# A change to a kernel

A Trainium2 kernel in raw Bass for eight cores. Each change is traced through the code before it is run; then its result is given, and at the end why.

## The inputs

From the reference program:

~~~python
kernel_name = 'mk_recurrent_d2_jaxref_r8_0f5d6e'
~~~

The reference program's inputs, by name, type and shape, before any split over the cores:

~~~text
L0_attn_x: float32 [2, 1024, 128]
L0_attn_w_qkv: float32 [384, 128]
L0_attn_w_out: float32 [128, 128]
L0_attn_b_out: float32 [128]
L0_ffn_gamma1: float32 [128]
L0_ffn_Wq: float32 [128, 128]
L0_ffn_bq: float32 [128]
L0_ffn_Wdown: float32 [128, 64]
L0_ffn_bdown: float32 [64]
L0_ffn_Wup: float32 [64, 256]
L0_ffn_bup: float32 [256]
L0_ffn_Wo: float32 [128, 128]
L0_ffn_bo: float32 [128]
L0_ffn_gamma2: float32 [128]
L0_ffn_Wg: float32 [128, 8]
L0_ffn_bg: float32 [8]
L0_ffn_We: float32 [8, 128, 128]
L1_attn_Wq: float32 [128, 128]
L1_attn_Aq: float32 [128, 8]
L1_attn_Bq: float32 [8, 128]
L1_attn_Wk: float32 [128, 128]
L1_attn_Ak: float32 [128, 8]
L1_attn_Bk: float32 [8, 128]
L1_attn_Wv: float32 [128, 128]
L1_attn_Av: float32 [128, 8]
L1_attn_Bv: float32 [8, 128]
L1_attn_Wp: float32 [128, 128]
L1_ffn_ln1_g: float32 [128]
L1_ffn_ln1_b: float32 [128]
L1_ffn_w1: float32 [512, 128]
L1_ffn_b1: float32 [512]
L1_ffn_ln2_g: float32 [512]
L1_ffn_ln2_b: float32 [512]
L1_ffn_w2: float32 [128, 512]
L1_ffn_b2: float32 [128]
~~~

## The kernel

This version passes the check below. Parts that the changes do not touch are left out, as marked.

~~~python
import concourse.bass as bass
from concourse import mybir
from contextlib import ExitStack
F32 = mybir.dt.float32
BF16 = mybir.dt.bfloat16
ALU = mybir.AluOpType
ACT = mybir.ActivationFunctionType
AX = mybir.AxisListType
NCORES = 8
B, N, D, H = 2, 1024, 128, 16
HD = D // H
P = 128
NT = N // P
PIECES = 2
QT = PIECES
TP = NT // PIECES
W = TP * P
SHARE = NCORES // B
L = 64
E = 8
HID = 512
HC = HID // P
R = 8
QUAD = 4
NQ = H // QUAD
OUT = HD + 1
BANK = 512
LIN = BANK // (D + H)
PARTS = 3
BLOCK = PARTS * HD
ROW_ALIBI = PARTS * BLOCK
ROW_MAX = ROW_ALIBI + PARTS
ROWS = ROW_MAX + 2 * PARTS
# ... lines 34 to 40 stand in the diff
LN_EPS = 1e-5
RMS_EPS = 1e-6
LOWEST = -3.0e38
ROUND = 1.5 * 2 ** 23
A_IDENT, A_LIN, A_WQ, A_MASK, A_PICK = 0, P, P + 3 * D, P + 4 * D, P + 4 * D + H
A_V = A_PICK + QUAD * OUT
V_G1, V_G2, V_BO, V_LN1G, V_LN1B, V_LN2G, V_LN2B = 0, 1, 2, 3, 4, 5, 5 + HC
V_COLS = 5 + 2 * HC
# ... lines 49 to 53 left out
M_IDENT, M_KQ, M_QK = 0, P, P + MASKED
M_COLS = M_QK + W
BIAS_ROWS = 32 * (PARTS - 1) + 1
def need(eng, sem, n):
    if n > 0:
        eng.wait_ge(sem, n)
def mixer_kernel(nc, a, out):
    with ExitStack() as c:
        def sb(name, shape, dt=F32):
            return c.enter_context(nc.sbuf_tensor(name, shape, dt))
# ... lines 64 to 73 left out
        cols = w_a[:, A_V:A_V + V_COLS]
# ... lines 75 to 84 left out
        pick = w_a[:, A_PICK:A_PICK + QUAD * OUT]
        masks = sb("masks", [P, M_COLS], BF16)
        ident_bf = masks[:, M_IDENT:M_IDENT + P]
        mask_kq = masks[:, M_KQ:M_KQ + MASKED]
        mask_qk = masks[:, M_QK:M_QK + W]
# ... lines 90 to 116 left out
        prod = sb("prod", [P, 2, 2, H * H * HD])
# ... lines 118 to 136 left out
        y_sb = sb("y_sb", [P, QT, D])
        gy = sb("gy", [P, QT, D])
        sgy = sb("sgy", [P, QT, D])
# ... lines 140 to 142 left out
        vr1 = sb("vr1", [P, QT])
        rln1 = sb("rln1", [P, QT])
        parts_q = sb("parts_q", [P, PARTS, QT * P], BF16)
        parts_k = sb("parts_k", [P, PIECES, PARTS, W], BF16)
        b_qkv = sb("b_qkv", [P, 3 * D + E])
        qa = sb("qa", [ROWS, QT, H, P], BF16)
        ka = sb("ka", [ROWS, PIECES, H, W], BF16)
        vg = sb("vg", [P, NT, H, 32])
        m = sb("m", [P, len(PASSES), H])
        mpart = sb("mpart", [P, 2, PARTS, OCT], BF16)
        mrest = sb("mrest", [P, 2, 2, OCT])
# ... lines 154 to 160 stand in the diff
        o_sb = sb("o_sb", [P, QT, D])
        asum = sb("asum", [P, 2])
        mean = sb("mean", [P, 2])
        inv = sb("inv", [P, 2])
# ... lines 165 to 167 left out
        be2_rep = sb("be2_rep", [P, HC, P])
        hst6 = sb("hst6", [P, QT, 6])
        hmv = sb("hmv", [P, QT, 2])
        hve = sb("hve", [P, QT])
# ... lines 172 to 179 stand in the diff
        p_B = psum("p_B", 1)
        p_F = psum("p_F", 1)
        p_C = psum("p_C", 1)
        p_M = psum("p_M", 2)
        p_X = psum("p_X", 1)
        p_S = psum("p_S", 2)
        t_o, t_x2, c_x2, c_g = (
            p_F[:, 0:P], p_F[:, P:2 * P], p_F[:, 2 * P:3 * P], p_F[:, 3 * P + 1:3 * P + 1 + E])
# ... lines 188 to 194 stand in the diff
        m_bank = (p_M[:, 0:BANK], p_M[:, BANK:2 * BANK])
        x_in = [sem(f"x_in{i}") for i in range(2)]
        wa_in, bq_in, lin_in, wb_in, wc_in, ops_in = sem("wa_in"), sem("bq_in"), sem("lin_in"), sem("wb_in"), sem("wc_in"), sem("ops_in")
# ... lines 198 to 207 left out
        projB, qkv_ok, p1_ok, s1_ok, mx_ok, sub_ok, exp_ok, sum_ok, rs_ok, p2_ok, or_ok, on_ok = (sem(n) for n in (
            "projB", "qkv_ok", "p1_ok", "s1_ok", "mx_ok", "sub_ok", "exp_ok", "sum_ok", "rs_ok", "p2_ok", "or_ok", "on_ok"))
# ... lines 210 to 218 left out
        stored_q = [sem(f"stored_q{i}") for i in range(QT)]
        stored_k = [sem(f"stored_k{i}") for i in range(PIECES)]
        rows_q = [sem(f"rows_q{i}") for i in range(QT)]
        rows_k = [[sem(f"rows_k{i}_{g}") for g in range(NQ)] for i in range(PIECES)]
# ... lines 223 to 226 left out
        m_in = [sem(f"m_in{i}") for i in range(UNITS // OCT)]
        e_ps, e_ok, pv_ps, o_evac, out_ps, rd_ok, o_norm = (sem(n) for n in (
            "e_ps", "e_ok", "pv_ps", "o_evac", "out_ps", "rd_ok", "o_norm"))
        mall_ok, fac_d, fac_ok, both_ok = sem("mall_ok"), sem("fac_d"), sem("fac_ok"), sem("both_ok")
# ... lines 231 to 233 left out
        EARLY, LATE, L1W, OPS = 3, 2, 3, 4 + TP
        STEPS = NT + 6
        GROUPS = [(0, 2), (2, NT)]
        T_GROUPS = [(0, 2), (2, TP), (TP, NT)]
        LIN_GROUPS = [(t, min(t + LIN, NT)) for t in range(0, NT, LIN)]
# ... lines 239 to 245 stand in the diff
        def stats_group(t):
            return 0 if t < GROUPS[0][1] else 1
        def t_group(t):
            return [t < hi for _, hi in T_GROUPS].index(True)
        def rows_at(t):
            return slice(t * P, (t + 1) * P)
        Q0, K0, Q1, K1 = range(2 * PIECES)
        def split_parts(n):
            return parts_q[:, :, rows_at(n // 2)] if n in (Q0, Q1) else parts_k[:, n // 2]
        def split_width(n):
            return P if n in (Q0, Q1) else W
        def split_bank(n):
            return (p_B if n == K1 else s_bank[1])[:, 0:split_width(n)]
        BANK_ORDER = []
        for u in range(UNITS):
            BANK_ORDER.append(("unit", u))
            if u > 0 and u % OCT == 0:
                BANK_ORDER.append(("maxima", u // OCT - 1))
        BANK_ORDER.append(("maxima", UNITS // OCT - 1))
        def unit_bank(u):
            return s_bank[BANK_ORDER.index(("unit", u)) % 2]
        def maxima_bank(oct_):
            return s_bank[BANK_ORDER.index(("maxima", oct_)) % 2][0:PARTS * OCT, 0:P // 2].bitcast(BF16)
        def wait_bank(eng, kind, i):
            k = BANK_ORDER.index((kind, i))
            if k >= 2:
                before, j = BANK_ORDER[k - 2]
                if before == "unit":
# ... lines 274 to 282 stand in the diff
            first = GROUPS[0][1]
            sp.dma_start(x_sb[:, 0:first, :], x_d[:, 0:first, :]).then_inc(x_in[0], 16)
            sp.dma_start(down[:], a["down"]).then_inc(wa_in, 16)
            sp.dma_start(x_sb[:, first:NT, :], x_d[:, first:NT, :]).then_inc(x_in[1], 16)
# ... lines 287 to 294 left out
            sp.dma_start(ident_bf, masks_d[:, 0:P]).then_inc(ops_in, 16)
            for k in range(TP):
                sp.dma_start(mask_kq[:, AT[k]:AT[k] + WIDTH[k]],
                             masks_d[:, P + k * P + FIRST_Q[k]:P + (k + 1) * P]).then_inc(ops_in, 16)
            sp.dma_start(mask_qk, masks_d[:, P + W:P + 2 * W]).then_inc(ops_in, 16)
            sp.dma_start(ka[ROW_ALIBI:ROWS], a["k_rows"].bitcast(BF16)).then_inc(ops_in, 16)
            sp.dma_start(qa[ROW_ALIBI:ROW_MAX].rearrange("r q h t -> r (q h t)"),
                         a["q_rows"].bitcast(BF16).rearrange("r h n -> r (h n)")).then_inc(ops_in, 16)
            def store_query(qt, part):
                sp.wait_ge((part1, part2, part3)[part], 2 * qt + 1)
                for copy in range(PARTS):
                    sp.dma_start(split_q[qt, part, copy], parts_q[:, part, rows_at(qt)]).then_inc(stored_q[qt], 16)
            def load_query(qt):
                sp.wait_ge(stored_q[qt], 16 * PARTS * PARTS)
                sp.dma_start(qa[0:ROW_ALIBI, qt].rearrange("r h t -> r (h t)"),
                             split_q[qt].rearrange("a c (d h) t -> (a c d) (h t)", d=HD)).then_inc(rows_q[qt], 16)
            def store_key(piece, part):
                sp.wait_ge((part1, part2, part3)[part], 2 * piece + 2)
                sp.dma_start(split_k[piece, part], parts_k[:, piece, part]).then_inc(stored_k[piece], 16)
            def load_key(piece, g):
                sp.wait_ge(stored_k[piece], 16 * PARTS)
                heads = slice(g * QUAD, (g + 1) * QUAD)
                src = split_k[piece].rearrange("a (d h) t -> (a d) h t", d=HD)[:, heads].rearrange("r h t -> r (h t)")
                for block in range(PARTS):
# ... lines 319 to 326 stand in the diff
                                 mrows[part * OCT:(part + 1) * OCT, oct_ % 2, :]).then_inc(m_in[oct_], 16)
            def store_output(qt):
                sp.wait_ge(y1_ok, qt + 1)
                sp.dma_start(out_t[:, qt, :], sgy[:, qt, :]).then_inc(out_done, 16)
            def all_stored():
                sp.wait_ge(out_done, 16 * QT)
            out_t = out.rearrange("(k p) d -> p k d", p=P)
            for part in range(PARTS):
                store_query(0, part)
            load_query(0)
            for part in range(PARTS):
                store_key(0, part)
            for g in range(NQ):
                load_key(0, g)
            for part in range(PARTS):
# ... lines 342 to 344 left out
            for part in range(PARTS):
                store_key(1, part)
            for g in range(NQ):
# ... lines 348 to 354 left out
        def _(v):
# ... lines 356 to 361 left out
            def statistics(group):
# ... lines 363 to 370 left out
                nc.vector.tensor_scalar(ve[:, lo:hi], mv[:, lo:hi, 1], LN_EPS, None, ALU.add).then_inc(ve_ok, 1)
                if group > 0:
                    nc.vector.tensor_scalar(nm[:, lo:hi], mv[:, lo:hi, 0], -1.0, None, ALU.mult).then_inc(nm_ok, 1)
# ... lines 374 to 376 left out
                nc.vector.tensor_tensor(vr[:, lo:hi], vr[:, lo:hi], mv[:, lo:hi, 1], ALU.mult).then_inc(vr_ok, 1)
# ... lines 378 to 421 left out
            def output_bias_parts():
# ... lines 423 to 425 left out
                for part in range(PARTS):
                    row = b_parts[32 * part:32 * part + 1]
# ... lines 428 to 432 left out
            def linear_quotients(group):
# ... lines 434 to 444 left out
                for j in range(n):
                    last = nc.vector.tensor_tensor(lin[:, b, j * D:(j + 1) * D].rearrange("p (h m) -> p h m", m=HD),
# ... lines 447 to 542 left out
            def ternary_weights():
# ... lines 544 to 546 left out
                for n in range(2):
                    nc.vector.tensor_scalar(w[n], w[n], inv[:, n:n + 1], ROUND, ALU.mult, ALU.add).then_inc(w1_v, 1)
# ... lines 549 to 551 left out
                for n in range(2):
                    nc.vector.tensor_scalar(w[n], w[n], 1.0, mean[:, n:n + 1], ALU.min, ALU.mult).then_inc(w1_v, 1)
            def ffn_bias(part):
                at, wide = (0, HID) if part == 0 else (HID, D)
                v.wait_ge(w1_ps, 3 + part)
                nc.vector.tensor_tensor(b_ffn[:, at:at + wide], p_X[:, 0:wide], b_ffn[:, at:at + wide], ALU.add).then_inc(w1_v, 1)
            def split_rest(n):
                v.wait_ge(part1, n + 1)
                nc.vector.tensor_tensor(split_bank(n), split_bank(n), split_parts(n)[:, 0], ALU.subtract).then_inc(rest_ok, 1)
            def split_last(n):
                parts = split_parts(n)
                v.wait_ge(part2, n + 1)
                nc.vector.tensor_tensor(parts[:, 2], split_bank(n), parts[:, 1], ALU.subtract).then_inc(part3, 1)
            def second_norm_factor():
                v.wait_ge(ve1_ok, TP + 1)
                nc.vector.reciprocal(vr1[:], ve1[:].rearrange("p (q t) -> p q t", t=TP)[:, :, 0]).then_inc(vr1_ok, 1)
                v.wait_ge(vr1_ok, 1)
                nc.vector.tensor_tensor(vr1[:], vr1[:], mv1[:].rearrange("p (q t) c -> p q t c", t=TP)[:, :, 0, 1], ALU.mult).then_inc(vr1_ok, 1)
                v.wait_ge(vr1_ok, 2)
                nc.vector.tensor_scalar(vr1[:], vr1[:], LN_EPS, None, ALU.add).then_inc(vr1_ok, 1)
            def hidden(qt):
                v.wait_ge(r_ln1, 1)
                v.wait_ge(ph_ok, qt + 1)
                v.wait_ge(w1_v, 11)
                v.wait_ge(so_ps, len(LIN_GROUPS))
                nc.vector.scalar_tensor_tensor(h[:, qt, :], p_X[:], rln1[:, qt:qt + 1],
                                               b_ffn[:, 0:HID], ALU.mult, ALU.add).then_inc(h_ok, 1)
            def hidden_statistics(qt):
                v.wait_ge(gelu_ok, qt + 1)
                nc.vector.bn_stats(hst6[:, qt, :], h[:, qt, :]).then_inc(hst, 1)
                v.wait_ge(hst, 3 * qt + 1)
                nc.vector.bn_aggr(hmv[:, qt, :], hst6[:, qt, :]).then_inc(hst, 1)
                v.wait_ge(hst, 3 * qt + 2)
                nc.vector.tensor_scalar(hve[:, qt:qt + 1], hmv[:, qt, 1:2], LN_EPS, None, ALU.add).then_inc(hst, 1)
            def keep_y():
                v.wait_ge(y_ps, 1)
                nc.vector.tensor_tensor(y_sb[:], p_X[:, 0:QT * D].rearrange("p (s d) -> p s d", d=D),
                                        b_ffn[:, HID:HID + D].unsqueeze(1).broadcast_to([P, QT, D]),
                                        ALU.add).then_inc(y_ok, 1)
            def silu_y():
# ... lines 592 to 602 stand in the diff
            def piece_factors():
                v.wait_ge(s_max, UNITS)
                nc.vector.tensor_tensor(m_all[:], m[:, 1, :], m[:, 2, :], ALU.max).then_inc(mall_ok, 1)
                v.wait_ge(mall_ok, 1)
# ... lines 607 to 631 stand in the diff
                v.wait_ge(gy_ok, 1)
                nc.vector.scalar_tensor_tensor(sgy[:, qt, :], p_B[:, 2 * P:3 * P], 0.5, gy[:, qt, :],
                                               ALU.mult, ALU.mult).then_inc(sgy_ok, 1)
                v.wait_ge(sgy_ok, qt + 1)
                nc.vector.tensor_tensor(sgy[:, qt, :], sgy[:, qt, :], x_sb[:, qt * TP, :], ALU.add).then_inc(y1_ok, 1)
# ... lines 637 to 652 left out
            for n in range(1, STEPS):
# ... lines 654 to 707 left out
                if n == 8:
                    split_rest(Q0)
# ... lines 710 to 714 left out
                    linear_quotients(1)
                if live(n - 5):
                    shift1(n - 5)
# ... lines 718 to 750 stand in the diff
        @block.tensor
        def _(pe):
            def fold_weights():
# ... lines 754 to 757 left out
                nc.tensor.matmul(p_F[:, 0:2 * D], b_down_rep[:], down[:, D:3 * D], start=True, stop=True).then_inc(prep_ps, 1)
            def transposes(group):
                need(pe, xT_ok, group)
# ... lines 761 to 767 left out
            def linear_projections(chunk):
# ... lines 769 to 772 left out
                nc.tensor.matmul(m_bank[0], w_a[:, A_LIN:A_LIN + D], xT[:, chunk * W:(chunk + 1) * W], start=True, stop=True).then_inc(lq_ps, 1)
                for j in range(TP):
                    last = nc.tensor.matmul(p_S[:, j * 2 * D:(j + 1) * 2 * D], xT[:, rows_at(chunk * TP + j)],
                                            w_a[:, A_LIN + D:A_LIN + 3 * D], start=True, stop=True)
                last.then_inc(lkv_ps, 1)
            def key_values(chunk):
                pe.wait_ge(ql_ok, 2 * chunk + 2)
                pe.wait_ge(vl_ok, chunk + 1)
                for t in range(chunk * TP, (chunk + 1) * TP):
                    last = nc.tensor.matmul(m_bank[1][:, 0:D + 1], kl[:, t, :], vl[:, t, :],
                                            start=(t == 0), stop=(t == NT - 1))
                if chunk == PIECES - 1:
                    last.then_inc(kv_ps, 1)
            def linear_numerators(group):
# ... lines 787 to 789 left out
                for t in range(lo, hi):
                    last = nc.tensor.matmul(s_bank[group % 2][:, (t - lo) * (D + H):(t - lo + 1) * (D + H)],
                                            ql_T[:, rows_at(t)], bdks[:], start=True, stop=True)
                last.then_inc(nd_ps, 1)
            def linear_transposes(group):
                lo, hi = LIN_GROUPS[group]
                pe.wait_ge(lin_ok, group + 1)
                for j in range(hi - lo):
                    last = nc.tensor.transpose(s_bank[group % 2][:, j * P:(j + 1) * P],
                                               lin[:, group % 2, j * D:(j + 1) * D], ident)
                last.then_inc(lin_T_ps, 1)
            def linear_output(group):
# ... lines 802 to 807 left out
                for j in range(hi - lo):
                    last = nc.tensor.matmul(s_bank[group % 2][:, j * D:(j + 1) * D], lin[:, group % 2, j * P:(j + 1) * P],
# ... lines 810 to 817 left out
            def layer1_weights():
# ... lines 819 to 824 left out
                for n in range(3):
                    last = nc.tensor.matmul(p_F[:, n * D:(n + 1) * D], lora[:, 0, n * D:(n + 1) * D],
# ... lines 827 to 843 left out
            def experts(t):
# ... lines 845 to 848 left out
                for k in range(2):
                    last = nc.tensor.matmul(m_bank[k], x2_T[:, t % 2, :],
# ... lines 851 to 855 left out
            def sum_scores(t, part):
# ... lines 857 to 859 left out
                for d in range(part * HD // 2, (part + 1) * HD // 2):
                    last = nc.tensor.matmul(c_sc.rearrange("p (h g) -> p h g", g=H), ident, products[:, d],
# ... lines 862 to 874 left out
            def project_queries(qt):
# ... lines 876 to 878 left out
                pe.wait_ge(x1T_ok, TP * qt + 1)
                nc.tensor.matmul(split_bank(2 * qt), w_c[:, C_QKV:C_QKV + D], x1T[:, rows_at(TP * qt)], start=True, stop=True).then_inc(kq_ps, 1)
            def project_keys(piece):
                pe.wait_ge(part3, 2 * piece + 1)
                need(pe, on_ok, NT if piece == 1 else 0)
                pe.wait_ge(x1T_ok, TP * (piece + 1))
                nc.tensor.matmul(split_bank(2 * piece + 1), w_c[:, C_QKV + D:C_QKV + 2 * D], x1T[:, piece * W:(piece + 1) * W],
                                 start=True, stop=True).then_inc(kq_ps, 1)
            def ffn_bias(part):
# ... lines 888 to 892 left out
                for k in range(HC):
                    last = nc.tensor.matmul(p_X[:, 0:D], be2_rep[:, k, :], w_c[:, C_W2 + k * D:C_W2 + (k + 1) * D],
                                            start=(k == 0), stop=(k == HC - 1))
                last.then_inc(w1_ps, 1)
            def hidden(qt):
                pe.wait_ge(w1_s, 5)
                pe.wait_ge(w1_v, 11)
                pe.wait_ge(vg_ok, NT)
                need(pe, h_ok, qt)
                nc.tensor.matmul(p_X[:], x1T[:, rows_at(TP * qt)], w1g[:], start=True, stop=True).then_inc(ph_ok, 1)
            def transpose_hidden(qt):
                pe.wait_ge(h_ok, QT)
                need(pe, hT_ok, qt)
                pe.wait_ge(hn_ok, qt + 1)
                for k in range(HC):
                    last = nc.tensor.transpose(p_X[:, k * P:(k + 1) * P], h[:, qt, k * P:(k + 1) * P], ident)
                last.then_inc(hn_T, 1)
            def second():
                pe.wait_ge(hT_ok, QT)
                for qt in range(QT):
                    for k in range(HC):
                        last = nc.tensor.matmul(p_X[:, qt * D:(qt + 1) * D], hT[:, qt, k * P:(k + 1) * P], w2g[:, k, :],
# ... lines 915 to 921 stand in the diff
                pe.wait_ge(ops_in, 16 * OPS)
                pe.wait_ge(so_ok, len(LIN_GROUPS))
                pe.wait_ge(part3, Q1 + 1)
                wait_bank(pe, "unit", u)
                nc.tensor.matmul(unit_bank(u), qa[0:ROW_MAX, qt, head], ka[0:ROW_MAX, piece, head, :],
                                 start=True, stop=True).then_inc(s_ps, 1)
            def transpose_maxima(oct_):
                pe.wait_ge(ops_in, 16 * OPS)
# ... lines 930 to 981 stand in the diff
                need(pe, of_ok, qt)
                nc.tensor.transpose(p_B[:, P:2 * P], o_sb[:, qt, :], ident).then_inc(of_ps, 1)
            def last_projection(qt):
                pe.wait_ge(of_ok, qt + 1)
                need(pe, sgy_ok, qt)
                nc.tensor.matmul(p_B[:, 2 * P:3 * P], of_T[:, qt, :], w_c[:, C_WP:C_WP + D], start=True, stop=True).then_inc(sp_ps, 1)
            def scores(lo, hi):
                for u in range(lo, hi):
                    unit_scores(u)
                    if u > 0 and u % OCT == 0:
                        transpose_maxima(u // OCT - 1)
# ... lines 993 to 1001 left out
            for n in range(1, STEPS):
# ... lines 1003 to 1056 left out
                    linear_numerators(1)
                if n == 4:
                    linear_transposes(0)
                if live(n - 3):
# ... lines 1061 to 1085 stand in the diff
            last_projection(1)
        @block.scalar
        def _(s):
            s.dma_start(w_a[:, A_WQ:A_COLS], a["w_a"][:, A_WQ:A_COLS]).then_inc(wa_in, 16)
# ... lines 1090 to 1100 left out
            def copy_xT(group):
                lo, hi = T_GROUPS[group]
                s.wait_ge(xs_T, hi)
                nc.scalar.copy(xT[:, lo * P:hi * P], p_X[:, 0:(hi - lo) * P]).then_inc(xT_ok, 1)
            def linear_exps(chunk):
# ... lines 1106 to 1108 left out
                nc.scalar.activation(mn[:, 0, :], m_bank[0], ACT.Relu, scale=-1.0).then_inc(mn_ok, 1)
# ... lines 1110 to 1112 left out
                nc.scalar.copy(vl[:, chunk * TP:(chunk + 1) * TP, 0:D], k_ps[:, :, 1, :]).then_inc(vl_ok, 1)
                s.wait_ge(mn_ok, 2 * chunk + 1)
                nc.scalar.activation(mn[:, 0, :], mn[:, 0, :], ACT.Exp, scale=-1.0).then_inc(ex_ok, 1)
                s.wait_ge(mn_ok, 2 * chunk + 2)
                nc.scalar.activation(mn[:, 1, :], mn[:, 1, :], ACT.Exp, scale=-1.0).then_inc(ex_ok, 1)
            def copy_linT(group):
                lo, hi = LIN_GROUPS[group]
                s.wait_ge(lin_T_ps, group + 1)
                nc.scalar.copy(lin[:, group % 2, 0:(hi - lo) * P], s_bank[group % 2][:, 0:(hi - lo) * P]).then_inc(linT_ok, 1)
# ... lines 1122 to 1126 left out
            def softmax_exp(t):
                s.wait_ge(sub_ok, t + 1)
                nc.scalar.activation(att[:, t % 2, :], att[:, t % 2, :], ACT.Exp).then_inc(exp_ok, 1)
# ... lines 1130 to 1143 left out
            def ffn_gains():
                nc.scalar.activation(w1g[:], w_c[:, C_W1:C_W1 + HID], ACT.Copy, scale=cols[:, V_LN1G:V_LN1G + 1]).then_inc(w1_s, 1)
                for k in range(HC):
                    last = nc.scalar.activation(w2g[:, k, :], w_c[:, C_W2 + k * D:C_W2 + (k + 1) * D], ACT.Copy,
# ... lines 1148 to 1153 left out
            def copy_x2T(t):
                s.wait_ge(x2_ps, t + 1)
                need(s, moe_ok, t - 1)
                nc.scalar.activation(x2_T[:, t % 2, :], t_x2, ACT.Identity, bias=cols[:, V_BO:V_BO + 1]).then_inc(x2T_ok, 1)
            def square_x2(t):
                s.wait_ge(x2_back, t + 1)
                s.wait_ge(set_ok, 6)
                nc.scalar.activation(sq[:], p_F[:, 2 * P:3 * P + 1], ACT.Square, accum_out=ss[:, t:t + 1]).then_inc(ss_ok, 1)
            def keep_x2(t):
                s.wait_ge(x2_back, t + 1)
                need(s, acc_ok, t - 1)
                nc.scalar.copy(em[:, t % 2, :, E], c_x2).then_inc(x2_ok, 1)
# ... lines 1166 to 1170 left out
            def weigh_experts(t):
# ... lines 1172 to 1174 left out
                for e in range(E):
                    last = nc.scalar.activation(em[:, t % 2, :, e], p_M[:, e * D:(e + 1) * D], ACT.Copy,
                                                scale=wg[:, t % 2, e:e + 1])
                last.then_inc(em_ok, 1)
# ... lines 1179 to 1182 left out
            def copy_x1T(t):
                s.wait_ge(xs1_T, t + 1)
                nc.scalar.copy(x1T[:, rows_at(t)], t_v).then_inc(x1T_ok, 1)
            def copy_values(t):
                s.wait_ge(v_ps, t + 1)
                s.wait_ge(set_vg, 2)
                nc.scalar.copy(vg[:, t, :, 0:HD], c_v.rearrange("p (h d) -> p h d", d=HD)).then_inc(vg_ok, 1)
            def first_part(n):
                s.wait_ge(kq_ps, n + 1)
                nc.scalar.copy(split_parts(n)[:, 0], split_bank(n)).then_inc(part1, 1)
            def second_part(n):
                s.wait_ge(rest_ok, n + 1)
                nc.scalar.copy(split_parts(n)[:, 1], split_bank(n)).then_inc(part2, 1)
            def copy_maxima(oct_):
                s.wait_ge(mT_ps, oct_ + 1)
                if oct_ >= 2:
                    s.wait_ge(m_in[oct_ - 2], 16 * PARTS)
                nc.scalar.copy(mrows[:, oct_ % 2, :], maxima_bank(oct_)).then_inc(mrow_ok, 1)
            def gelu(qt):
                s.wait_ge(h_ok, qt + 1)
                nc.scalar.activation(h[:, qt, :], h[:, qt, :], ACT.Gelu).then_inc(gelu_ok, 1)
            def copy_hT(qt):
                s.wait_ge(hn_T, qt + 1)
                nc.scalar.copy(hT[:, qt, :], p_X[:]).then_inc(hT_ok, 1)
# ... lines 1207 to 1222 stand in the diff
            def copy_of_T(qt):
                s.wait_ge(of_ps, qt + 1)
                nc.scalar.copy(of_T[:, qt, :], p_B[:, P:2 * P]).then_inc(of_ok, 1)
            for group, (lo, hi) in enumerate(T_GROUPS):
# ... lines 1227 to 1283 left out
                    copy_linT(2)
                if n == 6:
                    copy_linT(1)
# ... lines 1287 to 1311 stand in the diff
            nc.gpsimd.memset(vg[:], 0.0).then_inc(set_vg, 1)
            g.wait_ge(set_vg, 1)
            nc.gpsimd.memset(vg[:, :, :, HD:HD + 1], 1.0).then_inc(set_vg, 1)
            g.wait_ge(set_ok, 1)
            def inverse_deviation(group):
# ... lines 1317 to 1323 left out
                nc.gpsimd.tensor_tensor(nmr[:, lo:hi], nm[:, lo:hi], rstd[:, lo:hi], ALU.mult).then_inc(nmr_ok, 1)
# ... lines 1325 to 1328 left out
            def products_qk(t):
                g.wait_ge(qkv_ok, t + 1)
                need(g, s1_ok, t - 1)
                q = qkv[:, t % QKV_BUFS, 0:D].rearrange("p (h d) -> p h d", d=HD)
                k = qkv[:, t % QKV_BUFS, D:2 * D].rearrange("p (d g) -> p d g", d=HD)
                dst = prod[:, t % 2, 0, :].rearrange("p (h d g) -> p h d g", h=H, d=HD)
                for lo in (0, HD // 2):
                    d = slice(lo, lo + HD // 2)
                    nc.gpsimd.tensor_tensor(dst[:, :, d, :], q[:, :, d].unsqueeze(3).broadcast_to([P, H, HD // 2, H]),
                                            k[:, d, :].unsqueeze(1).broadcast_to([P, H, HD // 2, H]), ALU.mult).then_inc(p1_ok, 1)
            def products_av(t, part):
                g.wait_ge(exp_ok, t + 1)
                need(g, or_ok, 2 * (t - 1))
# ... lines 1342 to 1344 left out
                nc.gpsimd.tensor_tensor(prod[:, t % 2, 1, part * HALF:(part + 1) * HALF].rearrange("p (h d g) -> p h d g", g=H, d=HD),
                                        w.unsqueeze(2).broadcast_to([P, half_h, HD, H]),
                                        val.unsqueeze(1).broadcast_to([P, half_h, HD, H]), ALU.mult).then_inc(p2_ok, 1)
# ... lines 1348 to 1353 left out
            def root_second_norm():
                g.wait_ge(vr1_ok, 3)
                nc.gpsimd.tensor_tensor(rln1[:], vr1[:], half[:, 0:QT], ALU.pow).then_inc(r_ln1, 1)
            def root_hidden(qt):
# ... lines 1358 to 1364 stand in the diff
                nc.gpsimd.tensor_scalar(rest[:, 0], m[:, n, lo:lo + OCT], -1.0, None, ALU.mult).then_inc(mrest_ok, 1)
                g.wait_ge(mrest_ok, 4 * oct_ + 1)
                nc.gpsimd.tensor_copy(mp[:, 0], rest[:, 0]).then_inc(mrest_ok, 1)
                g.wait_ge(mrest_ok, 4 * oct_ + 2)
                nc.gpsimd.tensor_tensor(rest[:, 1], rest[:, 0], mp[:, 0], ALU.subtract).then_inc(mrest_ok, 1)
                g.wait_ge(mrest_ok, 4 * oct_ + 3)
                nc.gpsimd.tensor_copy(mp[:, 1], rest[:, 1]).then_inc(mrest_ok, 1)
                g.wait_ge(mrest_ok, 4 * oct_ + 4)
                nc.gpsimd.tensor_tensor(mp[:, 2], rest[:, 1], mp[:, 1], ALU.subtract).then_inc(mp_ok, 1)
            def normalise_hidden(qt):
                g.wait_ge(r_h, qt + 1)
                nc.gpsimd.tensor_scalar(h[:, qt, :], h[:, qt, :], hmv[:, qt, 0:1], hrstd[:, qt:qt + 1],
                                        ALU.subtract, ALU.mult).then_inc(hn_ok, 1)
# ... lines 1378 to 1389 left out
                    products_qk(n)
                if live(n - 3):
                    root_square(n - 3)
            root_second_norm()
            minus_maxima(0)
            minus_maxima(1)
            root_hidden(0)
            root_hidden(1)
            normalise_hidden(0)
            normalise_hidden(1)
            for oct_ in range(2, UNITS // OCT):
                minus_maxima(oct_)
def token_order(core):
    import numpy as np
    own = np.arange(N) % SHARE == core % SHARE
    pieces = [np.arange(N) // W == i for i in range(PIECES)]
    return np.concatenate([np.concatenate([np.flatnonzero(own & p), np.flatnonzero(~own & p)]) for p in pieces])
def constants(core):
# ... lines 1408 to 1419 left out
    for _ in range(PARTS):
        alibi.append(bf16(bias))
        bias = bias - value(alibi[-1])
    alibi = np.stack(alibi).reshape(PARTS, H, PIECES, W).transpose(0, 2, 1, 3)
    own_piece = np.eye(PIECES)[:, None, :, None, None]
    ones = bf16(np.broadcast_to(own_piece, (PIECES, PARTS, PIECES, H, W)).reshape(PIECES * PARTS, PIECES, H, W))
    hidden = np.where(keys[0:W][:, None] > by_tile[0][None, :], -1e30, 0.0)
# ... lines 1427 to 1432 left out
def shared(x):
# ... lines 1434 to 1437 left out
    head = np.arange(P) // HD
    mask = (head[:, None] == np.arange(H)[None, :]).astype(np.float32)
    pick = np.eye(P, dtype=np.float32).reshape(P, QUAD, 32)[:, :, 0:OUT].reshape(P, QUAD * OUT)
# ... lines 1441 to 1482 left out
~~~

## The check

Each version is built for the chip and then run in the instruction-level simulator with its race detector on. The run must end, and the outputs must be finite and agree with the reference within bounds. A version can fail by a data race, a semaphore race, a deadlock, NaN or inf, wrong values, a read of memory that it has not written, or a refusal by the build. The simulator fills memory that was never written with NaN and refuses most reads of bytes that still belong to an earlier tile.

## Change 1, to the kernel above

~~~diff
--- before.py
+++ after.py
@@ -34,7 +34,10 @@
 PASSES = [(0, 0, True), (1, 0, False), (1, 1, True)]
 UNITS = len(PASSES) * H
 OCT = 8
-FIRST_Q = [0] + [(j * P * SHARE // (SHARE - 1)) // SHARE // 2 * 2 for j in range(TP - 1)]
+OCTS = [(0, 0), (1, 0), (0, 8), (1, 8), (2, 0), (2, 8)]
+ITEMS = 2 * H + H
+QUADS = 2 * (H // 4)
+FIRST_Q = [0, 0] + [(P * SHARE // (SHARE - 1)) // SHARE // 2 * 2] * (TP - 2)
 WIDTH = [P - q for q in FIRST_Q]
 AT = [sum(WIDTH[:k]) for k in range(TP)]
 MASKED = sum(WIDTH)
@@ -154,7 +157,7 @@
         mrows = sb("mrows", [PARTS * OCT, 2, P], BF16)
         m_all = sb("m_all", [P, H])
         fac = sb("fac", [P, 2, H])
-        oT = sb("oT", [P, 2, P])
+        oT = sb("oT", [P, 2, QT * P])
         rd = sb("rd", [P, H])
         o_first = sb("o_first", [P, H, OUT])
         o_both = sb("o_both", [P, H, OUT])
@@ -172,8 +175,7 @@
         hrstd = sb("hrstd", [P, QT])
         thy = th
         of_T = sb("of_T", [P, QT, P])
-        pr = prod[:, 0].rearrange("p b n -> p (b n)").rearrange("p (s n) -> p s n", s=2 * QUAD)
-        masked = prod[:, 1, 0].rearrange("p (s n) -> p s n", n=W)
+        pr = prod[:].rearrange("p a b n -> p (a b n)").rearrange("p (s n) -> p s n", s=2 * QUAD)
         lin = mn
         h = mn
         hT = kl[:].rearrange("p k d -> p (k d)").rearrange("p (s n) -> p s n", s=QT)
@@ -188,7 +190,7 @@
         c_eps = p_F[:, 3 * P:3 * P + 1]
         c_sc = p_C[:, 0:H * H]
         c_acc = p_X[:, 2 * P:3 * P]
-        c_out = p_C[:, 0:H * OUT]
+        c_out = p_C[:, 0:len(PASSES) * H * OUT].rearrange("p (n c) -> p n c", n=len(PASSES))
         o_ps = p_B[:, 3 * D:4 * D]
         t_v, c_v = p_X[:, 0:P], p_X[:, P:2 * P]
         s_bank = (p_S[:, 0:BANK], p_S[:, BANK:2 * BANK])
@@ -239,7 +241,11 @@
         HALF = H * H * HD // 2
         AHEAD = {(11, 2): (0, 2), (12, 0): (2, 4), (12, 1): (4, 6), (12, 2): (6, 8), (13, 0): (8, 10), (13, 1): (10, 12), (13, 2): (12, 14)}
         FIRST_U = 14
-        FFN = 2
+        E_LAG = 8
+        VALUES_AT = {(2 * QUAD * q + 9 if q < NQ else 2 * H + QUAD * (q - NQ) + 5): q for q in range(QUADS)}
+        EVAC_AT = {e + 1: q for e, q in VALUES_AT.items()}
+        PICK_AT = {e + 3: q for e, q in VALUES_AT.items()}
+        END = max(PICK_AT) + 1
         block = c.enter_context(nc.Block())
         def live(t):
             return 0 <= t < NT
@@ -274,9 +280,19 @@
                     eng.wait_ge(s_max, j + 1)
                 else:
                     eng.wait_ge(mrow_ok, j + 1)
-        SPREAD = UNITS - H + QUAD
-        def e_bank(u):
-            return m_bank[u % 2] if u < SPREAD else (m_bank + s_bank)[u % 4]
+        def unit(u):
+            n, lo = OCTS[u // OCT]
+            return n, lo + u % OCT
+        SPREAD = ITEMS - 2 * QUAD
+        def e_bank(e):
+            return m_bank[e % 2] if e < SPREAD else (m_bank + s_bank)[e % 4]
+        def item_quad(e):
+            return e // (2 * QUAD) if e < 2 * H else (e - 2 * H) // QUAD + NQ
+        def item_slot(e):
+            return (e // 2 if e < 2 * H else e - 2 * H) % (2 * QUAD)
+        def item_view(tile, e):
+            cut = FIRST_Q[2 * (e % 2)]
+            return tile[:, 0:BANK].rearrange("p (k n) -> p k n", k=2)[:, :, cut:]
         @block.sync
         def _(sp):
             x_d = a["x"].rearrange("(k p) d -> p k d", p=P)
@@ -319,8 +335,9 @@
                     dst = ka[block * BLOCK:(block + 1) * BLOCK, piece, heads].rearrange("r h t -> r (h t)")
                     sp.dma_start(dst, src).then_inc(rows_k[piece][g], 16)
             def maxima_rows(oct_):
-                qt, piece, _ = PASSES[oct_ * OCT // H]
-                lo, row = oct_ * OCT % H, ROW_MAX + piece * PARTS
+                n, lo = OCTS[oct_]
+                qt, piece, _ = PASSES[n]
+                row = ROW_MAX + piece * PARTS
                 for part in range(PARTS):
                     sp.wait_ge(mrow_ok, oct_ + 1)
                     sp.dma_start(qa[row + part:row + part + 1, qt, lo:lo + OCT],
@@ -592,11 +609,11 @@
                 v.wait_ge(thy_ok, 1)
                 nc.vector.scalar_tensor_tensor(gy[:], thy[:], 1.0, y_sb[:], ALU.add, ALU.mult).then_inc(gy_ok, 1)
             def maximum(u):
-                n, dst = u // H, m[:, u // H, u % H:u % H + 1]
+                n, head = unit(u)
+                dst = m[:, n, head:head + 1]
                 v.wait_ge(s_ps, u + 1)
                 if PASSES[n][2]:
-                    v.wait_ge(s1_ok, NT)
-                    nc.vector.tensor_tensor_reduce(masked[:, u % 2, :], unit_bank(u), mask_qk, 1.0, LOWEST, ALU.add, ALU.max,
+                    nc.vector.tensor_tensor_reduce(unit_bank(u), unit_bank(u), mask_qk, 1.0, LOWEST, ALU.add, ALU.max,
                                                    dst).then_inc(s_max, 1)
                 else:
                     nc.vector.tensor_reduce(dst, unit_bank(u), AX.X, ALU.max).then_inc(s_max, 1)
@@ -607,25 +624,28 @@
                 nc.vector.tensor_tensor(fac[:], m[:, 1:3, :], m_all[:].unsqueeze(1).broadcast_to([P, 2, H]),
                                         ALU.subtract).then_inc(fac_d, 1)
             def divide(qt):
-                ot = c_out.rearrange("p (j r) -> p j r", r=OUT) if qt == 0 else o_both
+                ot = c_out[:, 0].rearrange("p (j r) -> p j r", r=OUT) if qt == 0 else o_both
                 if qt == 0:
                     v.wait_ge(out_ps, NQ)
                 else:
-                    v.wait_ge(both_ok, 3)
+                    v.wait_ge(both_ok, 4)
                 nc.vector.reciprocal(rd[:], ot[:, :, HD]).then_inc(rd_ok, 1)
                 v.wait_ge(rd_ok, qt + 1)
                 nc.vector.tensor_tensor(o_sb[:, qt, :].rearrange("p (j d) -> p j d", d=HD), ot[:, :, 0:HD],
                                         rd[:].unsqueeze(2).broadcast_to([P, H, HD]), ALU.mult).then_inc(o_norm, 1)
             def outputs(n):
-                ot = c_out.rearrange("p (j r) -> p j r", r=OUT)
-                v.wait_ge(out_ps, NQ * (n + 1))
+                ot = c_out[:, n].rearrange("p (j r) -> p j r", r=OUT)
+                v.wait_ge(out_ps, NQ * n)
+                f = [fac[:, k, :].unsqueeze(2).broadcast_to([P, H, OUT]) for k in range(2)]
+                if n == 1:
+                    nc.vector.tensor_copy(o_first[:], ot).then_inc(both_ok, 1)
+                    v.wait_ge(both_ok, 1)
+                    v.wait_ge(fac_ok, 1)
+                    nc.vector.tensor_tensor(o_first[:], o_first[:], f[0], ALU.mult).then_inc(both_ok, 1)
+                    return
                 v.wait_ge(fac_ok, 1)
-                f = fac[:, n - 1, :].unsqueeze(2).broadcast_to([P, H, OUT])
-                if n == 1:
-                    nc.vector.tensor_tensor(o_first[:], ot, f, ALU.mult).then_inc(both_ok, 1)
-                    return
-                nc.vector.tensor_tensor(o_both[:], ot, f, ALU.mult).then_inc(both_ok, 1)
-                v.wait_ge(both_ok, 2)
+                nc.vector.tensor_tensor(o_both[:], ot, f[1], ALU.mult).then_inc(both_ok, 1)
+                v.wait_ge(both_ok, 3)
                 nc.vector.tensor_tensor(o_both[:], o_both[:], o_first[:], ALU.add).then_inc(both_ok, 1)
             def last_x(qt):
                 v.wait_ge(sp_ps, qt + 1)
@@ -718,33 +738,30 @@
                 if n == 10:
                     second_norm_factor()
                 ahead(n, 2)
-            for e in range(UNITS + 12):
-                if e == 1:
-                    split_rest(K1)
-                if e == 3:
-                    split_last(K1)
-                if e == FFN + 2:
-                    hidden(0)
-                if e == FFN + 4:
-                    hidden(1)
-                if e == FFN + 7:
-                    hidden_statistics(0)
-                    hidden_statistics(1)
-                if e == FFN + 16:
-                    keep_y()
-                if e == FFN + 20:
-                    silu_y()
-                u = FIRST_U + e
+            for e in range(-E_LAG, END):
+                u = FIRST_U + E_LAG + e
                 if u < UNITS:
                     maxima(u, u + 1)
                 if u == UNITS:
                     piece_factors()
-                if e == 23:
+                if e == -E_LAG + 3:
+                    split_rest(K1)
+                if e == -E_LAG + 5:
+                    split_last(K1)
+                if e in (-E_LAG + 6, -E_LAG + 7):
+                    hidden(e + E_LAG - 6)
+                if e == 4:
+                    hidden_statistics(0)
+                    hidden_statistics(1)
+                if e == 14:
+                    keep_y()
+                if e == 18:
+                    silu_y()
+                if e == 2 * H + 6:
                     divide(0)
-                if e == 34:
+                    outputs(1)
+                if e == 2 * H + 12:
                     last_x(0)
-                if e == 42:
-                    outputs(1)
             outputs(2)
             divide(1)
             last_x(1)
@@ -915,7 +932,7 @@
                                                 start=(k == 0), stop=(k == HC - 1))
                 last.then_inc(y_ps, 1)
             def unit_scores(u):
-                n, head = u // H, u % H
+                n, head = unit(u)
                 qt, piece, causal = PASSES[n]
                 pe.wait_ge(rows_q[qt], 16)
                 pe.wait_ge(rows_k[piece][head // QUAD], 16 * PARTS)
@@ -930,52 +947,68 @@
                 pe.wait_ge(mp_ok, oct_ + 1)
                 wait_bank(pe, "maxima", oct_)
                 nc.tensor.transpose(maxima_bank(oct_), mpart[:, oct_ % 2].rearrange("p r j -> p (r j)"), ident_bf).then_inc(mT_ps, 1)
-            def unit_exponents(u):
-                n, head = u // H, u % H
-                qt, piece, causal = PASSES[n]
+            def item_exponents(e):
+                joint = e < 2 * H
+                head, piece = (e // 2, 0) if joint else (e - 2 * H, 1)
                 rows = ROW_MAX + PARTS * (1 + piece)
-                pe.wait_ge(m_in[u // OCT], 16 * PARTS)
-                if u < 2:
+                for oct_ in ([2 * (head // OCT), 2 * (head // OCT) + 1] if joint else [2 * QT + head // OCT]):
+                    pe.wait_ge(m_in[oct_], 16 * PARTS)
+                if e < 2:
                     pe.wait_ge(em_ok, NT)
-                elif u < SPREAD + 2:
-                    pe.wait_ge(e_ok, u - 1)
-                elif u < SPREAD + 4:
+                elif e < SPREAD + 2:
+                    pe.wait_ge(e_ok, e - 1)
+                elif e < SPREAD + 4:
                     pe.wait_ge(s_max, UNITS)
                     pe.wait_ge(mrow_ok, UNITS // OCT)
                 else:
-                    pe.wait_ge(e_ok, u - 3)
-                if causal:
-                    nc.tensor.matmul(e_bank(u)[:, 0:MASKED], ident_bf, mask_kq, start=True, stop=False)
+                    pe.wait_ge(e_ok, e - 3)
+                bank = e_bank(e)
+                if joint:
+                    chunks = (2 * (e % 2), 2 * (e % 2) + 1)
+                    cut = FIRST_Q[chunks[0]]
+                    for i, k in enumerate(chunks):
+                        nc.tensor.matmul(bank[:, i * QT * P:(i + 1) * QT * P].rearrange("p (q t) -> p q t", q=QT),
+                                         ka[0:rows, 0, head, k * P:(k + 1) * P], qa[0:rows, :, head, :],
+                                         start=i == 0, stop=False)
+                    cols = mask_kq[:, AT[chunks[0]]:AT[chunks[0]] + 2 * WIDTH[chunks[0]]].rearrange("p (k n) -> p k n", k=2)
+                    nc.tensor.matmul(bank.rearrange("p (k n) -> p k n", k=2)[:, :, cut:P], ident_bf, cols,
+                                     start=False, stop=True).then_inc(e_ps, 1)
+                    return
+                nc.tensor.matmul(bank[:, 0:MASKED], ident_bf, mask_kq, start=True, stop=False)
                 for k in range(TP):
-                    at, wide, first = (AT[k], WIDTH[k], FIRST_Q[k]) if causal else (k * P, P, 0)
-                    last = nc.tensor.matmul(e_bank(u)[:, at:at + wide], ka[0:rows, piece, head, k * P:(k + 1) * P],
-                                            qa[0:rows, qt, head, first:],
-                                            start=not causal, stop=not causal or k == TP - 1)
+                    last = nc.tensor.matmul(bank[:, AT[k]:AT[k] + WIDTH[k]], ka[0:rows, 1, head, k * P:(k + 1) * P],
+                                            qa[0:rows, 1, head, FIRST_Q[k]:], start=False, stop=k == TP - 1)
                 last.then_inc(e_ps, 1)
             def values(q):
-                n, g = q // NQ, q % NQ
-                qt, piece, causal = PASSES[n]
-                pe.wait_ge(e_ok, QUAD * (q + 1))
+                joint = q < NQ
+                piece, g = (0, q) if joint else (1, q - NQ)
+                pe.wait_ge(e_ok, 2 * QUAD * (q + 1) if joint else 2 * H + QUAD * (g + 1))
                 pe.wait_ge(vg_ok, NT if piece == 1 else TP)
                 pe.wait_ge(lg_ok, NT)
                 pe.wait_ge(x2_ok, NT)
                 need(pe, o_evac, q)
                 for k in range(TP):
-                    at, wide, first = (AT[k], WIDTH[k], FIRST_Q[k]) if causal else (k * P, P, 0)
+                    first = FIRST_Q[k]
                     for j in range(QUAD):
                         head = QUAD * g + j
-                        slot = (H * n + head) % (2 * QUAD)
-                        last = nc.tensor.matmul(p_F[32 * j:32 * (j + 1), first:P], vg[:, TP * piece + k, head, :],
-                                                pr[:, slot, at:at + wide], start=(k == 0), stop=(k == TP - 1))
+                        if joint:
+                            at, end = k * QT * P + first, QT * P
+                        else:
+                            at, end = AT[k], P
+                        last = nc.tensor.matmul(p_F[32 * j:32 * (j + 1), first:end], vg[:, TP * piece + k, head, :],
+                                                pr[:, head % (2 * QUAD), at:at + end - first], start=(k == 0), stop=(k == TP - 1))
                 last.then_inc(pv_ps, 1)
             def pick_outputs(q):
-                n, g = q // NQ, q % NQ
+                cols = slice(q % NQ * QUAD * OUT, (q % NQ + 1) * QUAD * OUT)
                 pe.wait_ge(o_evac, q + 1)
                 pe.wait_ge(sub_ok, NT)
-                need(pe, o_norm, 1 if n == 1 else 0)
-                need(pe, both_ok, 1 if n == 2 else 0)
-                nc.tensor.matmul(c_out[:, g * QUAD * OUT:(g + 1) * QUAD * OUT], oT[:, q % 2, :], pick,
-                                 start=True, stop=True).then_inc(out_ps, 1)
+                if q < NQ:
+                    nc.tensor.matmul(c_out[:, 0, cols], oT[:, q % 2, 0:P], pick, start=True, stop=True)
+                    nc.tensor.matmul(c_out[:, 1, cols], oT[:, q % 2, P:2 * P], pick, start=True, stop=True).then_inc(out_ps, 1)
+                    return
+                pe.wait_ge(o_norm, 1)
+                pe.wait_ge(both_ok, 1)
+                nc.tensor.matmul(c_out[:, 2, cols], oT[:, q % 2, 0:P], pick, start=True, stop=True).then_inc(out_ps, 1)
             def last_transpose(qt):
                 pe.wait_ge(o_norm, qt + 1)
                 pe.wait_ge(part3, K1 + 1)
@@ -1061,25 +1094,25 @@
                     back(n - 3)
                 ahead(n, 2)
             project_keys(1)
-            for e in range(UNITS + 12):
-                if e < UNITS:
-                    unit_exponents(e)
-                if e >= 5 and (e - 5) % QUAD == 0 and (e - 5) // QUAD < UNITS // QUAD:
-                    values((e - 5) // QUAD)
-                if e >= 9 and (e - 9) % QUAD == 0 and (e - 9) // QUAD < UNITS // QUAD:
-                    pick_outputs((e - 9) // QUAD)
-                u = FIRST_U + e
+            for e in range(-E_LAG, END):
+                if 0 <= e < ITEMS:
+                    item_exponents(e)
+                if e in VALUES_AT:
+                    values(VALUES_AT[e])
+                if e in PICK_AT:
+                    pick_outputs(PICK_AT[e])
+                u = FIRST_U + E_LAG + e
                 if u < UNITS:
                     scores(u, u + 1)
                 if u == UNITS:
                     transpose_maxima(UNITS // OCT - 1)
-                if e in (FFN, FFN + 2):
-                    hidden((e - FFN) // 2)
-                if e in (FFN + 11, FFN + 13):
-                    transpose_hidden((e - FFN - 11) // 2)
-                if e == FFN + 15:
+                if e in (-E_LAG + 5, -E_LAG + 6):
+                    hidden(e + E_LAG - 5)
+                if e in (8, 10):
+                    transpose_hidden((e - 8) // 2)
+                if e == 12:
                     second()
-                if e == 30:
+                if e == 2 * H + 9:
                     last_transpose(0)
                     last_projection(0)
             last_transpose(1)
@@ -1207,16 +1240,21 @@
             def y_tanh():
                 s.wait_ge(y_ok, 1)
                 nc.scalar.activation(thy[:], y_sb[:], ACT.Tanh, scale=0.5).then_inc(thy_ok, 1)
-            def exponential(u):
-                wide = MASKED if PASSES[u // H][2] else W
-                s.wait_ge(e_ps, u + 1)
-                s.wait_ge(or_ok, 2 * (NT - 1))
-                need(s, pv_ps, u // QUAD - 1)
-                nc.scalar.activation(pr[:, u % (2 * QUAD), 0:wide], e_bank(u)[:, 0:wide], ACT.Exp).then_inc(e_ok, 1)
+            def exponential(e):
+                s.wait_ge(e_ps, e + 1)
+                s.wait_ge(or_ok, 2 * (NT - 1) if item_slot(e) < QUAD else 2 * NT)
+                need(s, pv_ps, item_quad(e) - 1)
+                slot = pr[:, item_slot(e)]
+                if e < 2 * H:
+                    half_slot = slot[:, e % 2 * BANK:(e % 2 + 1) * BANK]
+                    nc.scalar.activation(item_view(half_slot, e), item_view(e_bank(e), e), ACT.Exp).then_inc(e_ok, 1)
+                    return
+                nc.scalar.activation(slot[:, 0:MASKED], e_bank(e)[:, 0:MASKED], ACT.Exp).then_inc(e_ok, 1)
             def evacuate(q):
+                wide = QT * P if q < NQ else P
                 s.wait_ge(pv_ps, q + 1)
                 need(s, out_ps, q - 1)
-                nc.scalar.copy(oT[:, q % 2, :], p_F[:, 0:P]).then_inc(o_evac, 1)
+                nc.scalar.copy(oT[:, q % 2, 0:wide], p_F[:, 0:wide]).then_inc(o_evac, 1)
             def piece_factors():
                 s.wait_ge(fac_d, 1)
                 nc.scalar.activation(fac[:], fac[:], ACT.Exp).then_inc(fac_ok, 1)
@@ -1287,25 +1325,25 @@
             ffn_gains()
             first_part(K1)
             second_part(K1)
-            for e in range(UNITS + 12):
-                if e == FFN + 5:
+            for e in range(-E_LAG, END):
+                if e == -1:
                     gelu(0)
                     gelu(1)
-                u = FIRST_U + e
+                u = FIRST_U + E_LAG + e
                 if u <= UNITS and u % OCT == 0:
                     copy_maxima(u // OCT - 1)
-                if e < UNITS:
+                if 0 <= e < ITEMS:
                     exponential(e)
-                if e >= 6 and (e - 6) % QUAD == 0 and (e - 6) // QUAD < UNITS // QUAD:
-                    evacuate((e - 6) // QUAD)
-                if e in (FFN + 12, FFN + 14):
-                    copy_hT((e - FFN - 12) // 2)
-                if e == FFN + 17:
+                if e in EVAC_AT:
+                    evacuate(EVAC_AT[e])
+                if e in (9, 11):
+                    copy_hT((e - 9) // 2)
+                if e == 15:
                     y_tanh()
-                if e == 30:
+                if e == 2 * H + 8:
+                    piece_factors()
+                if e == 2 * H + 9:
                     copy_of_T(0)
-                if e == 40:
-                    piece_factors()
             copy_of_T(1)
         @block.gpsimd
         def _(g):
@@ -1358,7 +1396,7 @@
                 g.wait_ge(hst, 3 * qt + 3)
                 nc.gpsimd.tensor_tensor(hrstd[:, qt:qt + 1], hve[:, qt:qt + 1], half[:, 0:1], ALU.pow).then_inc(r_h, 1)
             def minus_maxima(oct_):
-                n, lo = oct_ * OCT // H, oct_ * OCT % H
+                n, lo = OCTS[oct_]
                 mp, rest = mpart[:, oct_ % 2], mrest[:, oct_ % 2]
                 g.wait_ge(s_max, OCT * (oct_ + 1))
                 need(g, mT_ps, oct_ - 1)
~~~

### Trace

1. Hunks in diff order.
 - Constants: `OCTS`, `ITEMS`=48, `QUADS`=8; `FIRST_Q` becomes [0,0,42,42], so WIDTH [128,128,86,86], AT [0,128,256,342], MASKED 428.
 - SBUF: `oT` doubles; `pr` spans all of `prod`; `masked` goes.
 - PSUM: `c_out` takes 3·144=432 columns of p_C.
 - Schedule: `FFN` goes; `E_LAG`=8, `VALUES_AT`, `EVAC_AT`, `PICK_AT`, `END` come.
 - Helpers: `unit`, `e_bank`, the `item_*` functions; SPREAD is 40.
 - SP: `maxima_rows` uses `OCTS`.
 - DVE: `maximum` writes its bank in place and drops the s1_ok wait; `divide`/`outputs` change their `both_ok` counts; loop re-timed.
 - PE: `item_exponents`, `values`, `pick_outputs`; loop re-timed.
 - ACT: `exponential`, `evacuate`; loop re-timed.
 - GpSimd: only `minus_maxima` indexing; its instruction order is not in the diff.

2. Sizes. `prod` is 2·2·2048=8192 floats per partition, so `pr` is 8 slots of 1024. A joint head needs 4 chunks × 256 = 1024, an exact fit. `c_out` at 432 fp32 fits a 512-column bank. `oT` grows by 1 KiB per partition and the masks by 84 bytes, which is small.

3. Does the joint matmul accumulate correctly? For e even, chunks 0 and 1 go to columns 0:256 and 256:512, with `start=i == 0`. The Trainium skill's PSUM page states that the first matmul clears the bits of the whole bank on the quadrants it writes (here all four), and a later one without the flag overwrites where the bit is clear. Chunk 1 therefore overwrites and the mask matmul then adds over `[:, :, cut:P]`. For chunks 2, 3 the mask slice is 256:428, two rows of 86, matching 42:128. This holds.

4. Are unwritten `pr` columns read? `item_view` writes cut..256 of each chunk; `values` reads `k * QT * P + first` for 256−first columns, with the same cut (42 for k=2,3). For the last pass it reads AT[k], WIDTH[k], all inside 0:428. No gap.

5. Slot reuse in `pr`: quad q shares slots with q−2, and `need(s, pv_ps, item_quad(e) - 1)` covers that. Slots 0–3 lie in `prod[:, 0]`, last used by tile 6 (or_ok 14); slots 4–7 lie in `prod[:, 1]`, last used by tile 7 (or_ok 16). Both waits are present in `exponential`.

6. Bank reuse: e=2..41 waits e_ok ≥ e−1, so item e−2 has left its bank. e=42,43 take the score banks after s_max 48 and mrow_ok 6. e=44 onward waits e−3, so item e−4 has left. The in-place `tensor_tensor_reduce` finishes before `s_max`, and the next score or transposed maxima written to the bank waits through `wait_bank`. The result is fp32 with one tensor input in PSUM, as the skill's PSUM rules allow.

7. p_C and the output counts: each joint pick increments out_ps once, so 4 after q=3, read by `divide(0)` and `outputs(1)`. Pick q=4 waits o_norm 1 and both_ok 1, after both PSUM reads. both_ok goes 1 (copy), 2 (first scaled), 3 (second scaled), 4 (sum); `divide(1)` waits 4. Consistent.

8. Now the new loop timing. On PE, ACT and DVE, `u = FIRST_U + E_LAG + e` = 22+e. First trip e=−8: u=14. At e=−7, unit 15; at e=−6, u=16 and `transpose_maxima(1)`, which needs mp_ok 2. After `root_second_norm()`, GpSimd's tail runs `minus_maxima(0)`, `minus_maxima(1)`; the latter waits s_max 16, supplied by DVE at e=−7. That turn proceeds.

9. Middle trip: can `transpose_maxima(2)` at u=24, e=2, get its operand? PE at e=2 calls `scores(24, 25)`: `unit_scores(24)`, then, since 24 % 8 == 0, `transpose_maxima(2)`, with `pe.wait_ge(mp_ok, oct_ + 1)`, so mp_ok ≥ 3. The increment comes from GpSimd's `minus_maxima(2)`. In the unchanged tail that call stands in the `range(2, UNITS // OCT)` loop, after `root_hidden(0)`, `root_hidden(1)`, `normalise_hidden(0)`, `normalise_hidden(1)`.

10. What does `root_hidden(0)` need? It has `g.wait_ge(hst, 3 * qt + 3)`, so hst ≥ 3. The only increments of hst printed are in `hidden_statistics`, which DVE now calls at `if e == 4:`. In DVE's body `maxima(u, u + 1)` stands first. To reach the statistics DVE must therefore pass the maxima for e=2 (unit 24), e=3 (unit 25) and e=4 (unit 26).

11. Can unit 25 be maximised? `maximum(25)` begins `v.wait_ge(s_ps, u + 1)`, so s_ps ≥ 26. The 26th s_ps increment is `unit_scores(25)`, issued by PE at e=3. PE is still at e=2, held at mp_ok ≥ 3, and its later instructions lie behind that wait on its one stream. The cycle closes: PE waits mp_ok 3 ← GpSimd waits hst 3 ← DVE waits s_ps 26 ← PE.

12. Could another path break it? The body of `maxima` is left out, but it is called with the single unit u, and `maximum` carries the s_ps wait. GpSimd's tail has no earlier `minus_maxima(2)`. In the old timing u=14+e, the statistics ran at e=9, when u=23, and the transpose at e=10, so statistics came before the maxima of unit 24. That order closed the loop safely; the new one puts statistics at u=26, two units late.

13. Does the work before e=2 get that far? `hidden` on PE runs at e=−3,−2 and on DVE at e=−2,−1; `gelu` on ACT at e=−1 after h_ok. Item 0 waits m_in[0] and m_in[1], whose maxima are transposed at u=8 and u=16. Nothing printed stops these, so the engines reach the cycle, or are stuck before it.

14. Weighing: the arithmetic, slot, bank and count checks close, and no race was found ahead of the stall. The cycle of steps 9–11 depends only on program order and semaphore counts, so it arises on every schedule. The forecast is a deadlock around e=2 to 3 with PE, DVE and GpSimd holding one another.

Verdict before the run: it deadlocks (chance of passing: 3 in 100).

### Result

The version deadlocked.

~~~text
DeadlockException: Deadlock detected!
simulate(): machine quiescent with 21 timeline(s) still parked — deadlock:
  core 0 I-155: parked on SemWait { wait: SyncWait { sync_type: semaphore, id: 226, ant_name: Some("mrow_ok"), wait_mode: sem_ge_imm, wait_value: Some(3), wait_reg: None }, receive_overhead_ns: 0 }
  core 0 I-1599: parked on SemWait { wait: SyncWait { sync_type: semaphore, id: 224, ant_name: Some("mp_ok"), wait_mode: sem_ge_imm, wait_value: Some(3), wait_reg: None }, receive_overhead_ns: 12 }
  core 0 I-2691: parked on SemWait { wait: SyncWait { sync_type: semaphore, id: 225, ant_name: Some("mT_ps"), wait_mode: sem_ge_imm, wait_value: Some(3), wait_reg: None }, receive_overhead_ns: 4 }
  core 0 I-3052: parked on SemWait { wait: SyncWait { sync_type: semaphore, id: 212, ant_name: Some("hst"), wait_mode: sem_ge_imm, wait_value: Some(3), wait_reg: None }, receive_overhead_ns: 35 }
  core 0 I-816: parked on SemWait { wait: SyncWait { sync_type: semaphore, id: 221, ant_name: Some("s_ps"), wait_mode: sem_ge_imm, wait_value: Some(26), wait_reg: None }, receive_overhead_ns: 7 }
[cut]
~~~

## Trying a fix

Steps 9 to 11 found this fault: the parked waits `mp_ok` 3, `hst` 3 and `s_ps` 26 are its three links; `mT_ps` 3 and `mrow_ok` 3 follow from them. `if e == 4:` must place the statistics before unit 24, so e=1, unit 23, restores the old order.

~~~diff
--- before.py
+++ after.py
@@ -751,5 +751,5 @@
                 if e in (-E_LAG + 6, -E_LAG + 7):
                     hidden(e + E_LAG - 6)
-                if e == 4:
+                if e == 1:
                     hidden_statistics(0)
                     hidden_statistics(1)
~~~

At e=1 DVE has finished unit 23, so `s_max` reaches 24; `gelu` stands at e=-1 on ACT and needs nothing later. GpSimd then gets `hst` 3 and 6, normalises, and supplies `mp_ok` 3. Later turns were counted through `END` without another cycle: `hT_ok`, `y_ps`, `o_norm`, `fac_ok` and `of_ok` all have earlier suppliers. What remains is a race or value fault that the deadlock hid, in the left-out uses of p_C or p_F. Chance of passing: 86 in 100.

The patched version passed the check.

The run confirms the cure: no cycle, race or wrong value remained (the patched version was not run on a chip). Only the DVE turn 4 for the statistics is given up. Three phrases overreach. "must place the statistics before unit 24": before `maximum(25)` is enough. "restores the old order": the old statistics preceded unit 23's maximum. "all have earlier suppliers": DVE waits `fac_ok` at e=38 and ACT supplies it at e=40; PE waits `of_ok` at e=41 and ACT supplies it in that same turn. Neither wait closes a cycle.

## Why change 1 failed

Each engine issues its own stream in order behind its waits, so a wait blocks whatever stands after it. Before the change u = 14+e put the statistics at e=9, before unit 23's maximum and a turn before the transpose; that protected GpSimd's unchanged tail. The Trainium skill's page Debugging Trainium Hangs lists unsatisfiable semaphore waits as a cause of hangs, so a chip would hang too (not run).

The trace in hindsight. The forecast was right, and steps 9 to 11 decided it. Step 10 relied on the printed `hst` increments only, and step 12 on the left-out body of `maxima`; the parked waits bear both out. Step 13 left open whether an earlier stall intervenes; the engines did reach this cycle. The accumulation, slot, bank and `both_ok` counts of steps 3 to 7 are consistent with the patched version, which changes only the DVE turn of the statistics.

To carry over. When a software-pipelined loop is shifted against another engine's unchanged straight-line tail, recompute for each semaphore in that tail the iteration that supplies it and the iteration that needs what the tail produces next.
